# A change to a kernel

A Trainium2 kernel in Tile for eight cores. Each change is traced through the code before it is run; then its result is given, and at the end why.

## The inputs

From the reference program:

~~~python
kernel_name = 'mk_adj_ffn_d1_adj_r2_23b90b'
~~~

The reference program's inputs, by name, type and shape, before any split over the cores:

~~~text
x: bfloat16 [3327, 128]
adj: bfloat16 [3327, 3327]
L0_gnn_gat_W: bfloat16 [3, 128, 128]
L0_gnn_gat_a: bfloat16 [3, 256, 1]
L0_gnn_edge_Wih: bfloat16 [384, 128]
L0_gnn_edge_Whh: bfloat16 [384, 128]
L0_gnn_edge_bih: bfloat16 [384]
L0_gnn_edge_bhh: bfloat16 [384]
L0_gnn_node_Wih: bfloat16 [384, 128]
L0_gnn_node_Whh: bfloat16 [384, 128]
L0_gnn_node_bih: bfloat16 [384]
L0_gnn_node_bhh: bfloat16 [384]
L0_ffn_Wr: bfloat16 [128, 8]
L0_ffn_br: bfloat16 [8]
L0_ffn_ln_g: bfloat16 [8, 128]
L0_ffn_ln_b: bfloat16 [8, 128]
L0_ffn_W1: bfloat16 [8, 128, 512]
L0_ffn_b1: bfloat16 [8, 512]
L0_ffn_W2: bfloat16 [8, 512, 128]
L0_ffn_b2: bfloat16 [8, 128]
~~~

## The kernel

This version passes the check below. Parts that the changes do not touch are left out, as marked.

~~~python
import ml_dtypes
import numpy as np
import concourse.bass as bass
from concourse import mybir
N = 3327
D = 128
NC = 8
L = 416
Q = 104
KT = 26
NE = 8
H = 512
NH = 3
EPS = 1e-5
LO = 71.0
TOP = 70.0
RNG = LO + TOP
HB = 70.0
CUT = RNG - 16.0
HTOP = 80.0
F32 = mybir.dt.float32
BF = mybir.dt.bfloat16
U32 = mybir.dt.uint32
I32 = mybir.dt.int32
AF = mybir.ActivationFunctionType
OP = mybir.AluOpType
AX = mybir.AxisListType
PARTS = ((0, 2), (2, 4))
def input_shard_spec():
    return {}
def _consts():
    c = np.zeros((128, 628), np.float32)
# ... lines 33 to 52 left out
    c[:, 602:628] = np.arange(KT)[None, :]
    return c.astype(ml_dtypes.bfloat16)
def _general(tc, ins, out, cdram):
    nc = tc.nc
    x, adj = ins["x"], ins["adj"]
    V, S, T_ = nc.vector, nc.scalar, nc.tensor
    B, W, LT = Q, N + 1, N - 128 * (KT - 1)
    table = nc.dram_tensor("scores_tab", [6, W], F32)
    with tc.sbuf_pool(name="g_sb", bufs=1) as gp, tc.psum_pool(name="g_ps", bufs=1) as pp:
        def ft(shape, name, dt=F32):
            return gp.tile(shape, dt, name="g_" + name)
        def pt():
            return pp.tile([128, 512], F32, name="g_pt", tag="pt", bufs=2)
        def ptb():
            return pp.tile([128, 1024], BF, name="g_ptb", tag="ptb", bufs=1)
        def pa(i):
            return pp.tile([128, 512], F32, name="g_pa%d" % i, tag="pa%d" % i, bufs=1)
# ... lines 70 to 78 left out
        def turn(dst, src, np_, nf):
            p = pt()
            T_.transpose(p[0:nf, 0:np_], src, idf[0:np_, 0:np_])
            V.tensor_copy(dst, p[0:nf, 0:np_])
        def norm(dst, src, np_, nm):
            st = ft([np_, 6], "st" + nm)
            m = ft([np_, 2], "m" + nm)
            V.bn_stats(st[:], src)
            V.bn_aggr(m[:], st[:])
            S.activation(m[:, 1:2], m[:, 1:2], AF.Sqrt, bias=epsc[0:np_, :])
            V.reciprocal(m[:, 1:2], m[:, 1:2])
            V.tensor_scalar(dst, src, m[:, 0:1], m[:, 1:2], OP.subtract, OP.mult)
        xb = ft([128, KT, D], "xb", BF)
        V.memset(xb[:, KT - 1, :], 0.0)
# ... lines 93 to 118 left out
        G = ft([128, KT, 12], "G")
# ... lines 120 to 139 left out
        at, c = {}, 0
# ... lines 141 to 158 left out
        b2 = ft([1, NE, D], "b2", BF)
        nc.sync.dma_start(out=b2[:], in_=ins["L0_ffn_b2"][:, :].unsqueeze(0))
        wrb = ft([D, NE], "wrb", BF)
        wr = ft([D, NE], "wr")
# ... lines 163 to 168 left out
        A = ft([B, W], "A", BF)
# ... lines 170 to 172 left out
        def load(r0):
            nc.sync.dma_start(out=A[:, 0:N], in_=adj[bass.ds(r0, B), :])
            V.tensor_tensor(dt_[:], A[:, bass.ds(r0, B)], eye, OP.mult)
            V.tensor_reduce(de[:], dt_[:], AX.X, OP.add)
            V.tensor_tensor(A[:, bass.ds(r0, B)], A[:, bass.ds(r0, B)], off, OP.mult)
        def tile_T(t):
            p = ptb()
            T_.transpose(p[:, 0:B], A[:, t * 128:(t + 1) * 128], idb[0:B, 0:B])
            return p
        Pm = ft([128, 2, B], "Pm")
        s6 = ft([6, B], "s6")
# ... lines 184 to 204 left out
        sq = {k: ft([D, B], k) for k in ("hl", "wT", "ns", "es", "r", "z", "n", "hn", "sum", "xT")}
        rw = {k: ft([B, D], k) for k in ("x1", "xt", "xn", "acc")}
        lg, m8, i8 = ft([B, NE], "lg"), ft([B, 8], "m8"), ft([B, 8], "i8", U32)
        i2, ww, gts, gt2 = ft([B, 2], "i2"), ft([B, 2], "ww"), ft([B, NE], "gts"), ft([B, NE], "gt2")
        xe, ge = ft([D, B], "xe", BF), ft([128, 4, B], "ge", BF)
        ob = ft([B, D], "ob", BF)
        def cell(kind, j, src, dst):
# ... lines 212 to 223 left out
            S.activation(sq["n"][:], sq["hn"][:], AF.Tanh, bias=bias[:, 4 * j + 2:4 * j + 3])
            V.tensor_tensor(dst, sq["hl"][:], sq["n"][:], OP.subtract)
            V.tensor_tensor(dst, dst, sq["z"][:], OP.mult)
            V.tensor_tensor(dst, dst, sq["n"][:], OP.add)
        def rows(r0):
# ... lines 229 to 233 left out
            V.tensor_scalar(none[:], A[:], 0.0, -9e15, OP.is_equal, OP.mult)
            pn, pe = pa(0), pa(1)
            for t in range(KT):
                p = tile_T(t)
                V.tensor_copy(sq["wT"][:], p[:, 0:B])
                T_.matmul(pn[:, 0:B], h[:, t, :], sq["wT"][:], start=(t == 0), stop=(t == KT - 1))
            V.tensor_copy(sq["ns"][:], pn[:, 0:B])
            for i in range(NH):
                nc.sync.dma_start(out=ep[:, 0:N], in_=table[i, 0:N].partition_broadcast(B))
# ... lines 243 to 267 left out
            T_.matmul(p[0:B, 0:NE], sq["xT"][:], wr[:], start=True, stop=True)
            V.tensor_tensor(lg[:], p[0:B, 0:NE], br[:], OP.add)
            V.max(m8[:], lg[:])
            V.max_index(i8[:], m8[:], lg[:])
            V.tensor_copy(i2[:], i8[:, 0:2])
            V.tensor_tensor(dif[:], m8[:, 0:1], m8[:, 1:2], OP.subtract)
            S.activation(dif[:], dif[:], AF.Tanh, scale=0.5)
            V.tensor_scalar(ww[:, 0:1], dif[:], 0.5, 0.5, OP.mult, OP.add)
            V.tensor_scalar(ww[:, 1:2], dif[:], -0.5, 0.5, OP.mult, OP.add)
            V.tensor_scalar(gts[:], iot[:], i2[:, 0:1], ww[:, 0:1], OP.is_equal, OP.mult)
            V.tensor_scalar(gt2[:], iot[:], i2[:, 1:2], ww[:, 1:2], OP.is_equal, OP.mult)
            V.tensor_tensor(gts[:], gts[:], gt2[:], OP.add)
            turn(sq["xT"][:], rw["xn"][:], B, 128)
            V.tensor_copy(rw["acc"][:], rw["x1"][:])
            lg_, lb_, b1_ = at["L0_ffn_ln_g"], at["L0_ffn_ln_b"], at["L0_ffn_b1"]
            for e in range(NE):
# ... lines 284 to 288 left out
                for c in range(4):
                    k = b1_ + 4 * e + c
                    S.activation(ge[:, c, :], p[:, c * B:(c + 1) * B], AF.Gelu, bias=cols[:, k:k + 1])
                p = pt()
                for c in range(4):
                    T_.matmul(p[0:B, 0:D], ge[:, c, :], W2[:, e, c, :], start=(c == 0), stop=False)
                T_.matmul(p[0:B, 0:D], one[:], b2[:, e, :], start=False, stop=True)
                V.scalar_tensor_tensor(rw["acc"][:], p[0:B, 0:D], gts[:, e:e + 1], rw["acc"][:], OP.mult, OP.add)
            V.tensor_copy(ob[:], rw["acc"][:])
            nc.sync.dma_start(out=out[bass.ds(r0, B), :], in_=ob[:])
        for body in (scores, rows):
# ... lines 300 to 302 left out
def kernel(tc, ins, outs):
# ... lines 304 to 306 left out
    V, S, G, T_ = nc.vector, nc.scalar, nc.gpsimd, nc.tensor
# ... lines 308 to 310 left out
    with tc.sbuf_pool(name="const", bufs=1) as cp, \
         tc.sbuf_pool(name="big", bufs=1) as bp, \
         tc.sbuf_pool(name="work", bufs=2) as wp, \
         tc.psum_pool(name="ps", bufs=1) as pp:
        tp_tags, tp_n = ['tp', 'py'], [0]
        def tpt():
            tp_n[0] += 1
            return pp.tile([128, 1024], BF, tag=tp_tags[tp_n[0] % len(tp_tags)], bufs=1, name="tp")
        def mm():
            return pp.tile([128, 512], F32, tag="mm", bufs=2, name="mm")
        def bigt():
            return pp.tile([128, 2048], BF, tag="big", bufs=2, name="bigt")
        def big():
            return pp.tile([128, 2, 512], F32, tag="big", bufs=2, name="big")
        NM = max(T1 - T0 for T0, T1 in PARTS) * Q
        ct = cp.tile([128, 628], BF, name="ct")
        epsc = cp.tile([128, 3], F32, name="epsc")
        scr = cp.tile([128, 1], F32, name="scr")
        iof = cp.tile([128, 128], BF, name="iof")
        ist = bp.tile([128, 128, KT], BF, name="ist", tag="W2")
        G.iota(iof[:], pattern=[[1, 128]], base=1, channel_multiplier=0, allow_small_or_imprecise_dtypes=True)
        xs = bp.tile([128, KT, D], BF, name="xs", tag="xs")
        A = bp.tile([Q, 4, N + 1], BF, name="A", tag="A")
# ... lines 334 to 339 left out
        sa = cp.tile([6, D], BF, name="sa")
        gw = cp.tile([D, NH, D], BF, name="gw")
# ... lines 342 to 349 left out
        sm = cp.tile([28, D], BF, name="sm")
        xl = cp.tile([Q, 4, D], BF, name="xl")
# ... lines 352 to 362 left out
        nc.sync.dma_start(out=xl[96:Q - 1].rearrange("q t d -> q (t d)"),
                          in_=x[bass.ds(r0 + 384, 28), :].rearrange("(q t) d -> q (t d)", t=4))
        nc.sync.dma_start(out=xl[Q - 1:Q, 0:3, :], in_=x[bass.ds(r0 + 412, 3), :].unsqueeze(0))
        nc.sync.dma_start(out=xl[Q - 1:Q, 3, :], in_=x[bass.ds(rl, 1), :])
        gru_n = {}
        for k in ("edge_Wih", "edge_Whh", "node_Wih", "node_Whh"):
            gru_n[k] = cp.tile([D, 3, D], BF, name="n_" + k)
# ... lines 370 to 375 left out
        dg = cp.tile([1, Q, 4], BF, name="dg")
# ... lines 377 to 379 left out
        nc.sync.dma_start(out=dg[:, Q - 1, 0:3], in_=adj[:, :].rearrange("a b -> (a b)")
                          [bass.ds(rd + (L - 4) * (N + 1), 3, N + 1)].unsqueeze(0))
        nc.sync.dma_start(out=dg[:, Q - 1, 3:4], in_=adj[bass.ds(rl, 1), bass.ds(rl, 1)])
        W1 = bp.tile([D, NE, H], BF, name="W1")
        nc.sync.dma_start(out=W1[:], in_=ins["L0_ffn_W1"][:, :, :].rearrange("e d h -> d e h"))
        b2 = cp.tile([NE, D], BF, name="b2")
        nc.sync.dma_start(out=b2[:], in_=ins["L0_ffn_b2"][:, :])
        wr = cp.tile([D, NE], BF, name="wr")
        nc.sync.dma_start(out=wr[:], in_=ins["L0_ffn_Wr"][:, :])
        br = cp.tile([Q, NE], BF, name="br")
        nc.sync.dma_start(out=br[:], in_=ins["L0_ffn_br"][:].partition_broadcast(Q))
        idb = ct[:, 0:128]
        idf = cp.tile([128, 128], F32, name="idf")
        selu = cp.tile([128, NH], F32, name="selu")
        iot = cp.tile([Q, NE], F32, name="iot")
        onesb = cp.tile([128, 128], BF, name="onesb")
        G.memset(onesb[:], 1.0)
        Gs = cp.tile([128, KT, 32], BF, name="Gs")
        G.memset(Gs[:], 0.0)
        wS = cp.tile([128, KT, 32], BF, name="wS")
        G.memset(wS[:], 0.0)
        mhalf = cp.tile([Q, 4, 2], F32, name="mhalf")
        G.memset(mhalf[:], -0.5)
        onr = cp.tile([1, 128], BF, name="onr")
        G.memset(onr[:], 1.0)
        def stats(src, st, ts):
            for t in ts:
                V.bn_stats(st[:, t, :], src(t))
        def mean_var(st, parts, n, mu, vv, nm):
            dm = cp.tile([parts, n], F32, name=nm + "dm")
            V.tensor_tensor(mu, st[:, :, 1], st[:, :, 4], OP.add)
            V.tensor_tensor(dm[:], st[:, :, 1], st[:, :, 4], OP.subtract)
            V.tensor_tensor(vv, st[:, :, 2], st[:, :, 5], OP.add)
            V.tensor_scalar(mu, mu, 0.5, None, OP.mult)
            V.scalar_tensor_tensor(dm[:], dm[:], 0.25, dm[:], OP.mult, OP.mult)
            V.scalar_tensor_tensor(vv, vv, 1.0 / D, dm[:], OP.mult, OP.add)
        def split3(dst, src, shape, nm):
            r1 = cp.tile(shape, F32, name=nm + "r1")
            V.tensor_copy(dst(0), src)
            V.tensor_tensor(r1[:], src, dst(0), OP.subtract)
            V.tensor_copy(dst(1), r1[:])
            V.tensor_tensor(dst(2), r1[:], dst(1), OP.subtract)
        AT = bp.tile([128, KT, L], BF, name="AT")
        P = bp.tile([128, KT, L], BF, name="P", tag="P")
        xT = bp.tile([D, KT, 128], BF, name="xT", tag="xT")
        mu = cp.tile([128, KT], F32, name="mu")
        rs = cp.tile([128, KT], F32, name="rs")
        ast = cp.tile([128, KT, 6], F32, name="ast")
        def undiag(T):
            dsl = A[:, T, bass.ds(pid_v * L + T, Q, 4)]
            V.tensor_tensor(dsl, dsl, ct[0:Q, 369:473], OP.mult)
        def transA(T, copy8):
            Ar = A[:, T, :].rearrange("q (p t) -> q t p", t=KT)
            p = bigt()
            for i in range(18):
                o = (i // 9) * 1024 + (i % 9) * Q
                T_.transpose(p[:, o:o + Q], Ar[:, i, :], idb[0:Q, 0:Q])
            S.copy(AT[:, 0:18, T * Q:(T + 1) * Q].rearrange("p (b t) q -> p b t q", b=2),
                   p[:].rearrange("p (b n) -> p b n", b=2)[:, :, 0:9 * Q].rearrange("p b (t q) -> p b t q", q=Q))
            p = tpt()
            for i in range(8):
                T_.transpose(p[:, i * Q:(i + 1) * Q], Ar[:, 18 + i, :], idb[0:Q, 0:Q])
            copy8(AT[:, 18:26, T * Q:(T + 1) * Q], p[:, 0:8 * Q].rearrange("p (t q) -> p t q", q=Q))
        def mask(T):
            c = slice(T * Q, (T + 1) * Q)
            V.tensor_scalar(P[:, 18:26, c], AT[:, 18:26, c], 0.0, None, OP.is_gt)
            V.tensor_scalar(P[:, 0:18, c], AT[:, 0:18, c], 0.0, None, OP.is_gt)
        E_ = mybir.EngineType
        mr = tc.manual_schedule(engines={E_.PE, E_.DVE, E_.Activation})
        mr.__enter__()
        hs = bp.tile([128, D + 5, KT], BF, name="hs", tag="hs")
        S.copy(ist[:], iof[:].unsqueeze(2).broadcast_to([128, 128, KT]))
        S.copy(idf[:], ct[:, 0:128])
        src = lambda t: xs[:, t, :]
# ... lines 454 to 465 left out
        saT = cp.tile([128, 6], BF, name="saT")
        gwT = cp.tile([D, NH, D], BF, name="gwT")
# ... lines 468 to 473 left out
        wa = cp.tile([D, NH], F32, name="wa")
        wr1 = cp.tile([D, NH], F32, name="wr1")
        waS = cp.tile([D, 9], BF, name="waS")
        cs = cp.tile([128, NH], F32, name="cs")
# ... lines 478 to 483 left out
        stats(src, ast, range(20, 21))
        V.tensor_tensor(wr1[:], wa[:], waS[:, 0:3], OP.subtract)
        undiag(2)
        V.tensor_copy(waS[:, 3:6], wr1[:])
        stats(src, ast, range(21, 22))
        V.tensor_tensor(waS[:, 6:9], wr1[:], waS[:, 3:6], OP.subtract)
        stats(src, ast, range(22, KT))
        mean_var(ast, 128, KT, mu[:], rs[:], "a")
# ... lines 492 to 499 left out
        gt = cp.tile([128, KT, NH], F32, name="gt")
        gm = cp.tile([128, KT, NH], F32, name="gm")
        gr1 = cp.tile([128, KT, NH], F32, name="gr1")
        V.tensor_reduce(cs[:], p9[:, 0:9].rearrange("p (k h) -> p h k", h=NH), AX.X, OP.add)
        V.tensor_reduce(gt[:], pg[:, 0:9 * KT].rearrange("p (t k h) -> p t h k", k=3, h=NH), AX.X, OP.add)
        V.tensor_tensor(gm[:], mu[:].unsqueeze(2).broadcast_to([128, KT, NH]),
                        cs[:].unsqueeze(1).broadcast_to([128, KT, NH]), OP.mult)
        undiag(3)
        V.tensor_tensor(gt[:], gt[:], gm[:], OP.subtract)
        mask(1)
        V.reciprocal(rs[:], rs[:])
        V.tensor_tensor(gt[:], gt[:], rs[:].unsqueeze(2).broadcast_to([128, KT, NH]), OP.mult)
        V.tensor_copy(Gs[:, :, 0:3], gt[:])
        transA(2, V.tensor_copy)
        V.tensor_tensor(gr1[:], gt[:], Gs[:, :, 0:3], OP.subtract)
        V.tensor_copy(Gs[:, :, 3:6], gr1[:])
        V.tensor_tensor(Gs[:, :, 6:9], gr1[:], Gs[:, :, 3:6], OP.subtract)
        mask(2)
        transA(3, V.tensor_copy)
        S.copy(selu[:], ct[:, 128:131])
        mask(3)
        ps = mm()
        pu = mm()
        us = wp.tile([128, L], F32, name="us", bufs=1)
        el = cp.tile([NH, Q, 4], F32, name="el")
        def score(T0, T1):
            for t in range(KT):
                g = t % 4
                T_.matmul(ps[32 * g:32 * g + 32, T0 * Q:T1 * Q], Gs[:, t, :], P[:, t, T0 * Q:T1 * Q],
                          start=(t < 4), stop=(t >= KT - 4), tile_position=(0, 32 * g), skip_group_check=True)
        def gather(T0, T1):
            c0, c1 = T0 * Q, T1 * Q
            S.copy(us[:, c0:c1], ps[:, c0:c1])
            T_.matmul(pu[0:NH, c0:c1], selu[:], us[:, c0:c1], start=True, stop=True)
            S.copy(el[:, :, T0:T1].rearrange("h q t -> h t q"), pu[0:NH, c0:c1].rearrange("h (t q) -> h t q", q=Q))
        sp = tpt()
        T_.transpose(sp[:, 0:28], sm[:, :], idb[0:28, 0:28])
        smT = cp.tile([128, 28], F32, name="smT")
        Ce = cp.tile([D, NE, D], BF, name="Ce")
        def make_Ce(e):
            S.activation(Ce[:, e, 0:D - 1], ct[:, 137:264], AF.Copy, scale=smT[:, e:e + 1])
            S.copy(Ce[:, e, D - 1:D], smT[:, 8 + e:9 + e])
# ... lines 542 to 550 left out
        atd = nc.dram_tensor("adj_cols", [128 * KT, L], BF)
        nc.scalar.dma_start(out=atd[:, :].rearrange("(p t) n -> p t n", t=KT), in_=AT[:])
        S.copy(hs[:, D + 3, :], ct[:, 601:602].broadcast_to([128, KT]))
        S.copy(hs[:, D + 4, :], ct[:, 602:628])
        bias = cp.tile([D, 8], F32, name="bias")
# ... lines 556 to 560 left out
        whA = bp.tile([128, 4, D, KT], BF, name="whA", tag="A")
        ngs = cp.tile([128, 9], F32, name="ngs")
# ... lines 563 to 565 left out
        def negatives_s(i0, i1):
            for i in range(i0, i1):
                S.activation(junk_s, AT[:, 2 * i:2 * i + 2, :], AF.Relu, scale=-1.0, accum_out=ngs[:, i:i + 1])
        def negatives_v(i):
            V.tensor_scalar(junk_v, AT[:, 10 + 4 * i:14 + 4 * i, :], 0.0, 0.0, OP.min, OP.add,
                            accum_out=ngs[:, 5 + i:6 + i])
        negatives_s(0, 2)
        ev = cp.tile([128, NH, KT], F32, name="ev")
# ... lines 574 to 578 left out
        xc = bp.tile([128, D, KT], BF, name="xc", tag="xc")
        rsb = cp.tile([128, KT], BF, name="rsb")
        def centre(d0, d1):
            G.tensor_tensor(xc[:, d0:d1, :], xs[:, :, d0:d1].rearrange("p t d -> p d t"),
                            mu[:].unsqueeze(1).broadcast_to([128, d1 - d0, KT]), OP.subtract)
            V.tensor_tensor(hs[:, d0:d1, :], xc[:, d0:d1, :], rsb[:].unsqueeze(1).broadcast_to([128, d1 - d0, KT]), OP.mult)
        V.tensor_copy(rsb[:], rs[:])
        centre(0, 64)
        centre(64, 128)
        gruT = {}
        def gru_w(k):
            p = tpt()
            for g in range(3):
                T_.transpose(p[:, g * D:(g + 1) * D], gru_n[k][:, g, :], idb)
            gruT[k] = cp.tile([D, 3, D], BF, name="t_" + k)
            S.copy(gruT[k][:].rearrange("p a b -> p (a b)"), p[:, 0:3 * D])
        W1p = bp.tile([D, NE, H], BF, name="W1p")
        def w1_mm(e0):
            p = big()
            for i in range(2):
                T_.matmul(p[:, i, :], Ce[:, e0 + i, :], W1[:, e0 + i, :], start=True, stop=True)
            return p
        def w1_cp(e0, p):
            S.copy(W1p[:, e0:e0 + 2, :], p[:])
            add_b1(e0, e0 + 2)
        def add_b1(e0, e1):
            G.dma_start(out=W1p[127:128, e0:e1, :], in_=ins["L0_ffn_b1"][e0:e1, :].unsqueeze(0), accum_op=OP.add)
        wp0 = w1_mm(0)
        ks = ("edge_Wih", "edge_Whh", "node_Wih", "node_Whh")
        nsb = cp.tile([D, L], BF, name="nsb")
        def neighbour_sums(T0, T1, ps, ts):
            c = slice(T0 * Q, T1 * Q)
            n = (T1 - T0) * Q
            for t in ts:
                T_.matmul(ps[:, 0:n], hs[:, 0:D, t], AT[:, t, c], start=(t == 0), stop=(t == KT - 1))
                if t == KT - 1:
                    S.copy(nsb[:, c], ps[:, 0:n])
        pns = pp.tile([128, 512], F32, tag="tp", bufs=1, name="pns")
        neighbour_sums(0, 4, pns, range(0, 6))
        mx = cp.tile([128, NH], F32, name="mx")
        mg = cp.tile([NH, 1], F32, name="mg")
        ex = cp.tile([128, 2, NH, KT], F32, name="ex")
        wE = cp.tile([128, 6, KT], BF, name="wE")
        wR = cp.tile([128, NH, KT], BF, name="wR")
        mk = cp.tile([128, KT], F32, name="mk")
        cu = cp.tile([128, KT], F32, name="cu")
        cb_ = cp.tile([128, 1], BF, name="cb")
        po = cp.tile([128, KT], BF, name="po")
        wh0 = bp.tile([128, D, KT], BF, name="wh0", tag="xT")
        Sel = whA[:, 2]
        whs = [wh0[:], whA[:, 0], whA[:, 1]]
        mul = cp.tile([Q, 4], F32, name="mul")
        rsl = cp.tile([Q, 4], F32, name="rsl")
        vl = cp.tile([Q, 4], F32, name="vl")
        lst = cp.tile([Q, 4, 6], F32, name="lst")
# ... lines 634 to 643 left out
        p = mm()
        T_.matmul(p[:, 0:NH], mg[:].broadcast_to([NH, 128]), idf[0:NH, 0:NH], start=True, stop=True)
        neighbour_sums(0, 4, pns, range(9, 22))
        V.tensor_tensor(ex[:, 0], ev[:], p[:, 0:NH].unsqueeze(2).broadcast_to([128, NH, KT]), OP.subtract)
        V.tensor_scalar(ex[:, 1], ex[:, 0], LO, TOP, OP.subtract, OP.min)
        S.activation(wE[:, 0:3, :], ex[:, 1], AF.Exp)
        S.activation(wE[:, 3:6, :], ex[:, 0], AF.Exp, bias=epsc[:, 2:3])
        V.tensor_tensor(wR[:], wE[:, 0:3, :], rs[:].unsqueeze(1).broadcast_to([128, 3, KT]), OP.mult)
        S.copy(wS[:, :, 0:6].rearrange("p t w -> p w t"), wE[:])
        S.activation(scr[:], epsc[:, 1:2], AF.Gelu)
        def make_wh(h):
            V.tensor_tensor(whs[h], xc[:], wR[:, h:h + 1, :].broadcast_to([128, D, KT]), OP.mult)
        make_wh(0)
        V.tensor_reduce(mk[:], ex[:, 0].rearrange("p h t -> p t h"), AX.X, OP.max)
# ... lines 658 to 660 left out
        hl = cp.tile([Q, 4, D], F32, name="hl")
        for T in range(4):
            V.tensor_scalar(hl[:, T, :], xl[:, T, :], mul[:, T:T + 1], rsl[:, T:T + 1], OP.subtract, OP.mult)
        ps = mm()
        for t in range(KT):
# ... lines 666 to 668 left out
        dsb = cp.tile([128, L], BF, name="dsb")
# ... lines 670 to 677 left out
        def dens():
            p = mm()
            for w in range(2):
                for T in range(4):
                    T_.matmul(p[0:12, 128 * w:128 * w + Q], ct[:, 273 + 12 * (4 * w + T):285 + 12 * (4 * w + T)],
                              dsb[:, T * Q:(T + 1) * Q], start=(T == 0), stop=(T == 3))
            return p
        def high(pn, h, c0, n):
            T_.matmul(pn[:, 1, 0:n], whi[:, h, :], ATs[:, c0:c0 + n], start=True, stop=True)
        def numer(h, c0, n, mids={}, hi=True):
            pn = big()
            for t in range(KT):
                for f in mids.get(t, ()):
                    f()
                T_.matmul(pn[:, 0, 0:n], whs[h][:, :, t], AT[:, t, c0:c0 + n], start=(t == 0), stop=(t == KT - 1))
            if hi:
                high(pn, h, c0, n)
            return pn
        rB = cp.tile([D, NH, 2, L], BF, name="rB")
        def spread(h):
            for w in range(2):
                pr = mm()
                for T in range(4):
                    k = 4 * h + T
                    T_.matmul(pr[:, T * Q:(T + 1) * Q], idb[0:12, k:k + 1].broadcast_to([12, 128]), rb[:, w, :],
                              start=True, stop=True)
                S.copy(rB[:, h, w, :], pr[:, 0:L])
        def scaled(h, pn, T0, T1):
            n = (T1 - T0) * Q
            nr = wp.tile([D, 2, n], BF, name="nr%d" % h, tag="nr%d" % h, bufs=1)
            V.tensor_tensor(nr[:], pn[:, :, 0:n], rB[:, h, :, T0 * Q:T1 * Q], OP.mult)
            return nr
        def support(nrs, n, pe, copy):
            for h in range(NH):
                for w in range(2):
                    T_.matmul(pe[:, 0:n], gw[:, h, :], nrs[h][:, w, :],
                              start=(h + w == 0), stop=(h == NH - 1 and w == 1))
            es = wp.tile([D, n], BF, name="es", tag="es")
            copy(es[:], pe[:, 0:n])
            return es
        T0, T1 = PARTS[0]
        n0 = (T1 - T0) * Q
        nrs = []
        box = {}
        def mid0():
            box["d"] = dens()
        poff = pp.tile([128, 512], F32, tag="py", bufs=1, name="poff")
        def position():
            T_.matmul(poff[:, 0:1], ct[:, 473:601], cb_[:], start=True, stop=True)
        pn0 = numer(0, T0 * Q, n0, {4: [position], 13: [mid0]}, hi=False)
        V.scalar_tensor_tensor(po[:], cu[:], poff[:, 0:1], mk[:], OP.add, OP.mult)
        V.tensor_tensor(Sel, ist[:], po[:].unsqueeze(1).broadcast_to([128, 128, KT]), OP.is_equal)
        make_wh(1)
        p = box["d"]
        dd = cp.tile([12, 2, Q], F32, name="dd")
        sel = cp.tile([12, Q], F32, name="selm")
        ds = cp.tile([12, Q], F32, name="dsel")
        rb = cp.tile([12, 2, Q], BF, name="rb")
# ... lines 736 to 745 left out
        ATs = cp.tile([128, L], BF, name="ATs")
        whi = cp.tile([128, NH, D], BF, name="whi")
        ph_ = pp.tile([128, 512], F32, tag="py", bufs=1, name="ph_")
        for t in range(KT):
            T_.matmul(ph_[:, 0:D + 5], Sel[:, :, t], hs[:, :, t], start=(t == 0), stop=(t == KT - 1))
        hi = cp.tile([128, D + 5], F32, name="hi")
        S.copy(hi[:], ph_[:, 0:D + 5])
        sloti = cp.tile([128, 1], U32, name="sloti")
# ... lines 754 to 762 left out
        negatives_v(2)
        nrs.append(scaled(0, pn0, T0, T1))
        negatives_v(0)
        nrs.append(scaled(1, pn1, T0, T1))
        negatives_v(1)
        negatives_v(3)
        mr.__exit__(None, None, None)
        W2 = bp.tile([D, NE, 4 * D], BF, name="W2", tag="W2")
# ... lines 771 to 773 left out
        dB = cp.tile([D, L], F32, name="dB")
# ... lines 775 to 778 left out
        hT = cp.tile([D, L], F32, name="hT")
        hTb = cp.tile([D, L], BF, name="hTb")
# ... lines 781 to 785 left out
        xlT = cp.tile([D, L], BF, name="xlT")
        S.copy(xlT[:], p[:, 0:L])
        dH = cp.tile([D, L], F32, name="dH")
        S.mul(dH[:], dB[:], 0.5)
        dh = cp.tile([D, L], F32, name="dh")
        V.tensor_tensor(dh[:], dH[:], hT[:], OP.mult)
        xd = cp.tile([D, L], F32, name="xd")
        V.tensor_tensor(xd[:], xlT[:], dh[:], OP.add)
        def hn_half(kind, b):
            p = mm()
            T_.matmul(p[:, 0:L], gruT[kind + "_Whh"][:, 2, :], hTb[:], start=True, stop=True)
            hn = cp.tile([D, L], F32, name=kind + "hn")
            S.activation(hn[:], p[:, 0:L], AF.Identity, bias=bias[:, b + 3:b + 4], scale=0.5)
            return hn
        def gru(kind, b, hn, src, c0, cn, bank):
            cl = slice(c0, c0 + cn)
            tg = []
            for g in range(2):
                p = bank()
                T_.matmul(p[:, 0:cn], gruT[kind + "_Whh"][:, g, :], hTb[:, cl], start=True, stop=False)
                T_.matmul(p[:, 0:cn], gruT[kind + "_Wih"][:, g, :], src, start=False, stop=True)
                t = wp.tile([D, NM], F32, name="mgate%d" % g, bufs=2)
                S.activation(t[:, 0:cn], p[:, 0:cn], AF.Tanh, bias=bias[:, b + g:b + g + 1], scale=0.5)
                tg.append(t)
            p = bank()
            T_.matmul(p[:, 0:cn], gruT[kind + "_Wih"][:, 2, :], src, start=True, stop=True)
            rn = wp.tile([D, NM], F32, name="mrn", bufs=2)
            V.scalar_tensor_tensor(rn[:, 0:cn], tg[0][:, 0:cn], 1.0, hn[:, cl], OP.add, OP.mult)
            V.tensor_tensor(rn[:, 0:cn], p[:, 0:cn], rn[:, 0:cn], OP.add)
            n = wp.tile([D, NM], F32, name="mnn", bufs=2)
            S.activation(n[:, 0:cn], rn[:, 0:cn], AF.Tanh, bias=bias[:, b + 2:b + 3])
            q = wp.tile([D, NM], F32, name="zd", bufs=2)
            V.tensor_tensor(q[:, 0:cn], hT[:, cl], n[:, 0:cn], OP.subtract)
            V.scalar_tensor_tensor(q[:, 0:cn], tg[1][:, 0:cn], 1.0, q[:, 0:cn], OP.add, OP.mult)
            return n[:, 0:cn], q[:, 0:cn]
        hn_e = hn_half("edge", 0)
        hn_n = hn_half("node", 4)
        X0 = cp.tile([D, L], F32, name="X0")
        def edge(T0, T1, bank):
            cl = slice(T0 * Q, T1 * Q)
            n, q = gru("edge", 0, hn_e, nsb[:, cl], T0 * Q, (T1 - T0) * Q, bank)
            V.scalar_tensor_tensor(X0[:, cl], q, 0.5, n, OP.mult, OP.add)
            V.tensor_tensor(X0[:, cl], X0[:, cl], dB[:, cl], OP.mult)
            V.tensor_tensor(X0[:, cl], X0[:, cl], xd[:, cl], OP.add)
        ab = [0]
        def bank():
            ab[0] += 1
            return pp.tile([128, 512], F32, tag=("tp", "py")[ab[0] % 2], bufs=1, name="bank")
        pn2 = numer(2, T0 * Q, n0)
        nrs.append(scaled(2, pn2, *PARTS[0]))
        es0 = support(nrs, n0, bank(), V.tensor_copy)
        edge(T0, T1, mm)
        wrf = cp.tile([D, NE], F32, name="wrf")
        V.tensor_copy(wrf[:], wr[:])
        p = mm()
        T_.matmul(p[:, 0:NE], onesb[:, :], wr[:], start=True, stop=True)
        csr = cp.tile([128, NE], F32, name="csr")
        V.tensor_copy(csr[:], p[:, 0:NE])
        def run(g):
            try:
                while True:
                    next(g)
            except StopIteration as end:
                return end.value
        def middle_a(pt, es, bank):
            T0, T1 = PARTS[pt]
            nT, c0, n_ = T1 - T0, T0 * Q, (T1 - T0) * Q
            cl = slice(c0, c0 + n_)
            tg = []
            for g in (0, 1):
                p = bank()
                T_.matmul(p[:, 0:n_], gruT["node_Whh"][:, g, :], hTb[:, cl], start=True, stop=False)
                T_.matmul(p[:, 0:n_], gruT["node_Wih"][:, g, :], es[:], start=False, stop=True)
                t = wp.tile([D, n_], F32, name="mgate%d" % g, bufs=2)
                S.activation(t, p[:, 0:n_], AF.Tanh, bias=bias[:, 4 + g:5 + g], scale=0.5)
                tg.append(t)
            p = mm() if pt else bank()
            T_.matmul(p[:, 0:n_], gruT["node_Wih"][:, 2, :], es[:], start=True, stop=True)
            yield
            rn = wp.tile([D, NM], F32, name="mrn", bufs=2)[:, 0:n_]
            V.scalar_tensor_tensor(rn, tg[0], 1.0, hn_n[:, cl], OP.add, OP.mult)
            V.tensor_tensor(rn, p[:, 0:n_], rn, OP.add)
            n = wp.tile([D, NM], F32, name="mnn", bufs=2)[:, 0:n_]
            S.activation(n, rn, AF.Tanh, bias=bias[:, 6:7])
            zd = wp.tile([D, NM], F32, name="zd", bufs=2)[:, 0:n_]
            V.scalar_tensor_tensor(zd, tg[1], 1.0, dH[:, cl], OP.subtract, OP.mult)
            zc = wp.tile([D, NM], F32, name="zc", bufs=2)[:, 0:n_]
            V.tensor_tensor(zc, tg[1], dh[:, cl], OP.mult)
            V.tensor_tensor(zc, zc, X0[:, cl], OP.add)
            yield
            x1T = wp.tile([D, n_], F32, name="x1T", tag="x1T")
            V.tensor_tensor(x1T[:], zd, n, OP.mult)
            V.tensor_tensor(x1T[:], zc, x1T[:], OP.subtract)
            return x1T
        def middle_b(pt, x1T):
            T0, T1 = PARTS[pt]
            nT, n_ = T1 - T0, (T1 - T0) * Q
            px = mm()
            for i in range(nT):
                T_.transpose(px[0:Q, i * D:(i + 1) * D], x1T[:, i * Q:(i + 1) * Q], idf[:])
            for i in range(nT):
                T_.matmul(px[0:Q, 400 + i * NE:400 + (i + 1) * NE], x1T[:, i * Q:(i + 1) * Q], wrf[:], start=True, stop=True)
            vv = cp.tile([Q, nT, 2], F32, name="vv_%d" % pt)
            nst = cp.tile([Q, nT, 6], F32, name="nst%d" % pt)
            mva = cp.tile([Q, nT, 2], F32, name="mva%d" % pt)
            for t in range(nT):
                V.bn_stats(nst[:, t, :], px[0:Q, t * D:(t + 1) * D])
            for t in range(nT):
                V.bn_aggr(mva[:, t, :], nst[:, t, :])
            mu2 = mva[:, :, 0]
            V.tensor_scalar(vv[:, :, 1], mva[:, :, 1], 1.0 + EPS, EPS * EPS, OP.mult, OP.add)
            V.tensor_scalar(vv[:, :, 0], mva[:, :, 1], EPS, None, OP.add)
            rr = cp.tile([Q, nT, 2], F32, name="rr_%d" % pt)
            G.tensor_tensor(rr[:], vv[:], mhalf[:, 0:nT, :], OP.pow)
            vv = rr
            xn = wp.tile([Q, nT, D], BF, name="xn", tag="xn")
            G.memset(xn[:, :, D - 1:D], 1.0)
            sh = [Q, nT, NE]
            lg = wp.tile(sh, F32, name="lg", tag="lg")
            lm = wp.tile(sh, F32, name="lm", tag="lm")
            V.tensor_tensor(lm[:], mu2.unsqueeze(2).broadcast_to(sh), csr[0:Q, :].unsqueeze(1).broadcast_to(sh), OP.mult)
            V.tensor_tensor(lg[:], px[0:Q, 400:400 + nT * NE].rearrange("q (t e) -> q t e", e=NE), lm[:], OP.subtract)
            yield
            for i in range(nT):
                V.tensor_scalar(xn[:, i, 0:D - 1], px[0:Q, i * D:(i + 1) * D - 1], mva[:, i, 0:1], vv[:, i, 1:2],
                                OP.subtract, OP.mult)
            yield
            p = pp.tile([128, 1024], BF, tag="mm", bufs=2, name="mmt")
            for i in range(nT):
                T_.transpose(p[:, i * Q:(i + 1) * Q], xn[:, i, :], idb[0:Q, 0:Q])
            xnT = wp.tile([D, n_], BF, name="xnT", tag="xnT")
            S.copy(xnT[:], p[:, 0:n_])
            V.tensor_tensor(lg[:], lg[:], vv[:, :, 0:1].broadcast_to(sh), OP.mult)
            V.tensor_tensor(lg[:], lg[:], br[:].unsqueeze(1).broadcast_to(sh), OP.add)
            x1 = wp.tile([Q, nT, D], F32, name="x1", tag="x1")
            S.copy(x1[:].rearrange("q t d -> q (t d)"), px[0:Q, 0:nT * D])
            return xnT, x1, lg
        def gates(pt, xnT, x1, lg):
            T0, T1 = PARTS[pt]
            nT, n_ = T1 - T0, (T1 - T0) * Q
            sh = [Q, nT, NE]
            m8 = wp.tile([Q, nT, 8], F32, name="m8", tag="m8")
            i8 = wp.tile([Q, nT, 8], U32, name="i8", tag="i8")
            for i in range(nT):
                V.max(m8[:, i, :], lg[:, i, :])
                V.max_index(i8[:, i, :], m8[:, i, :], lg[:, i, :])
            i2 = wp.tile([Q, nT, 2], F32, name="i2", tag="i2")
            V.tensor_copy(i2[:], i8[:, :, 0:2])
            ww = wp.tile([Q, nT, 2], F32, name="ww", tag="ww")
            V.tensor_tensor(ww[:, :, 0], m8[:, :, 0], m8[:, :, 1], OP.subtract)
            S.activation(ww[:, :, 0], ww[:, :, 0], AF.Tanh, scale=0.5)
            yield
            V.tensor_scalar(ww[:, :, 1], ww[:, :, 0], -0.5, 0.5, OP.mult, OP.add)
            V.tensor_scalar(ww[:, :, 0], ww[:, :, 0], 0.5, 0.5, OP.mult, OP.add)
            gts = wp.tile(sh, F32, name="gts", tag="gts")
            gt2 = wp.tile(sh, F32, name="gt2", tag="gt2")
            for i, dst in ((0, gts), (1, gt2)):
                V.tensor_tensor(dst[:], iot[:].unsqueeze(1).broadcast_to(sh), i2[:, :, i:i + 1].broadcast_to(sh), OP.is_equal)
                V.tensor_tensor(dst[:], dst[:], ww[:, :, i:i + 1].broadcast_to(sh), OP.mult)
            V.tensor_tensor(gts[:], gts[:], gt2[:], OP.add)
            return xnT, gts, x1
        def b2_term(pt, gts):
            T0, T1 = PARTS[pt]
            nT, n_ = T1 - T0, (T1 - T0) * Q
            gb = wp.tile([Q, nT, NE], BF, name="gb", tag="gb")
            V.tensor_copy(gb[:], gts[:])
            yield
            p = pp.tile([128, 1024], BF, tag="mm", bufs=2, name="mmt")
            for i in range(nT):
                T_.transpose(p[0:NE, i * Q:(i + 1) * Q], gb[:, i, :], idb[0:Q, 0:Q])
            gT = wp.tile([NE, n_], BF, name="gT", tag="gT")
            S.copy(gT[:], p[0:NE, 0:n_])
            yield
            p = mm()
            for i in range(nT):
                T_.matmul(p[0:Q, i * D:(i + 1) * D], gT[:, i * Q:(i + 1) * Q], b2[:], start=True, stop=True)
            return p
        def up_mm(pt, e, xnT):
            n_ = (PARTS[pt][1] - PARTS[pt][0]) * Q
            Wv = W1p[:, e, :].rearrange("d (p c) -> d c p", c=4)
            p = big()
            for c in range(4):
                T_.matmul(p[:, c // 2, c % 2 * n_:(c % 2 + 1) * n_], Wv[:, c, :], xnT[:], start=True, stop=True)
            return p
        def up_act(pt, p):
            n_ = (PARTS[pt][1] - PARTS[pt][0]) * Q
            ge = wp.tile([D, 4, n_], BF, name="ge", tag="ge", bufs=3)
            S.activation(ge[:].rearrange("p (a b) n -> p a (b n)", a=2), p[:, :, 0:2 * n_], AF.Gelu)
            return ge
        def down(pt, e, ge, gts, acc, mine):
            nT = PARTS[pt][1] - PARTS[pt][0]
            py = pp.tile([128, 512], F32, tag=("py", "tp")[e % 2], bufs=1, name="py")
            for i in range(nT):
                for c in range(4):
                    T_.matmul(py[0:Q, i * D:(i + 1) * D], ge[:, c, i * Q:(i + 1) * Q], W2[:, e, c * D:(c + 1) * D],
                              start=(c == 0), stop=(c == 3))
            for i in range(nT):
                dst = mine[:, i * D:(i + 1) * D] if e == NE - 1 else acc[:, i, :]
                V.scalar_tensor_tensor(dst, py[0:Q, i * D:(i + 1) * D], gts[:, i, e:e + 1], acc[:, i, :],
                                       OP.mult, OP.add)
        ov = out[0:7 * L, :].rearrange("(r q t) d -> q r (t d)", q=Q, t=4)
        ov7 = out[7 * L:N - 3, :].rearrange("(q t) d -> q (t d)", t=4)
        ove = out[N - 3:N, :].rearrange("(q t) d -> q (t d)", q=1)
        def deliver(pt, mine):
            T0, T1 = PARTS[pt]
            w_ = (T1 - T0) * D + (2 if pt == 0 else 0)
            every = bp.tile([Q, NC, w_], BF, name="every%d" % pt, tag=("xc", "P")[pt])
            with tc.collective(replica_groups=[list(range(NC))], shared_outs=[every[:]], sems=1) as cc:
                (recv,) = cc.sems
                inc = cc.remote_dma_broadcast_einops(every[:], mine[:, 0:w_], remote_sem=recv,
                                                     repeat="R q f -> S q R f")
                cc.wait_inc(recv, inc, acquire=[every[:]])
            cs_ = slice(T0 * D, T1 * D)
            nc.sync.dma_start(out=ov[:, :, cs_], in_=every[:, 0:7, 0:(T1 - T0) * D])
            q7 = nc.scalar if pt else nc.sync
            q7.dma_start(out=ov7[:, cs_], in_=every[0:Q - 1, 7, 0:(T1 - T0) * D])
            w = (min(T1, 3) - T0) * D
            if w:
                q7.dma_start(out=ove[:, T0 * D:T0 * D + w], in_=every[Q - 1:Q, 7, 0:w])
            return every
        x1 = run(middle_a(0, es0, bank))
        for e in range(2, NE):
            p = mm()
            T_.matmul(p[:], Ce[:, e, :], W1[:, e, :], start=True, stop=True)
            S.copy(W1p[:, e, :], p[:])
        add_b1(2, NE)
        xnT0, acc0, lg0 = run(middle_b(0, x1))
        T0, T1 = PARTS[1]
        n1 = (T1 - T0) * Q
        nrs = []
        edge(T0, T1, bank)
        for h in range(2):
            pn = numer(h, T0 * Q, n1)
            nrs.append(scaled(h, pn, T0, T1))
        neg = cp.tile([128, 2], F32, name="neg")
        V.tensor_reduce(neg[:, 0:1], ngs[:, 0:5], AX.X, OP.add)
        V.tensor_reduce(neg[:, 1:2], ngs[:, 5:9], AX.X, OP.add)
        V.tensor_tensor(neg[:, 0:1], neg[:, 0:1], neg[:, 1:2], OP.subtract)
        V.tensor_reduce(neg[:, 1:2], ex[:, 0], AX.XY, OP.max)
        V.tensor_scalar(neg[:, 0:1], neg[:, 0:1], 0.0, None, OP.is_gt)
        V.tensor_scalar(neg[:, 1:2], neg[:, 1:2], RNG + HB + HTOP, None, OP.is_gt)
        V.tensor_tensor(neg[:, 0:1], neg[:, 0:1], neg[:, 1:2], OP.add)
        V.tensor_reduce(neg[:, 1:2], po[:], AX.X, OP.max)
        V.tensor_scalar(neg[:, 1:2], neg[:, 1:2], 128.5, None, OP.is_gt)
        odd = cp.tile([128, 1], F32, name="odd")
        V.tensor_tensor(neg[:, 0:1], neg[:, 0:1], neg[:, 1:2], OP.add)
        negb = cp.tile([128, 1], BF, name="negb")
        V.tensor_copy(negb[:], neg[:, 0:1])
        p = mm()
        T_.matmul(p[:, 0:1], onesb[:], negb[:], start=True, stop=True)
        V.tensor_scalar(odd[:], p[:, 0:1], 0.0, None, OP.is_gt)
        mine = [cp.tile([Q, 2 * D + 2], BF, name="mine0"), cp.tile([Q, 2 * D], BF, name="mine1")]
        mr = tc.manual_schedule(engines={E_.PE, E_.DVE, E_.Activation})
        mr.__enter__()
        st = {}
        gg = gates(0, xnT0, acc0, lg0)
        def first():
            next(gg)
            p = up_mm(0, 0, xnT0)
            st["ge"] = up_act(0, p)
        def b2_add(acc, p):
            af = acc[:].rearrange("q t d -> q (t d)")
            V.tensor_tensor(af, af, p[0:Q, 0:2 * D], OP.add)
        pn = numer(2, T0 * Q, n1, {14: [first]})
        V.tensor_copy(mine[0][:, 2 * D:2 * D + 2], odd[0:Q, :].broadcast_to([Q, 2]))
        gts0 = run(gg)[1]
        gb_ = b2_term(0, gts0)
        next(gb_)
        nrs.append(scaled(2, pn, T0, T1))
        es1 = support(nrs, n1, bank(), S.copy)
        seq = [(pt, e) for pt in range(2) for e in range(NE)]
        xnT = [xnT0, None]
        gts = [gts0, None]
        acc = [acc0, None]
        next(gb_)
        def up(k):
            pt, e = seq[k]
            return up_mm(pt, e, xnT[pt])
        p = up(1)
        ga = middle_a(1, es1, bank)
        next(ga)
        ge = [st["ge"], up_act(0, p)]
        x1 = run(ga)
        for k, (pt, e) in enumerate(seq):
            if k + 2 < len(seq):
                p = up(k + 2)
                ge.append(up_act(seq[k + 2][0], p))
            if k == 1:
                gm_ = middle_b(1, x1)
                next(gm_)
                b2_add(acc0, pb)
            elif k == 3:
                next(gm_)
            down(pt, e, ge.pop(0), gts[pt], acc[pt], mine[pt])
            if k == 0:
                pb = run(gb_)
            elif k == 3:
                xnT[1], acc[1], lg1 = run(gm_)
            elif k == 4:
                gg = gates(1, xnT[1], acc[1], lg1)
                next(gg)
            elif k == 5:
                gts[1] = run(gg)[1]
                gb_ = b2_term(1, gts[1])
                next(gb_)
            elif k == 6:
                next(gb_)
            elif k == 7:
                pb = run(gb_)
                ev0 = deliver(0, mine[0])
            elif k == 8:
                b2_add(acc[1], pb)
        fl = cp.tile([1, 1], F32, name="fl")
        fi = cp.tile([1, 1], I32, name="fi")
        V.tensor_reduce(fl[:], ev0[0:1, :, 2 * D], AX.X, OP.max)
        V.tensor_copy(fi[:], fl[:])
        mr.__exit__(None, None, None)
        deliver(1, mine[1])
        flag = nc.values_load(fi[0:1, 0:1], min_val=0, max_val=1)
    with tc.If(flag != 0):
        _general(tc, ins, out, cdram)
~~~

## The check

Each version is built for the chip and then run in the instruction-level simulator with its race detector on. The run must end, and the outputs must be finite and agree with the reference within bounds. A version can fail by a data race, a semaphore race, a deadlock, NaN or inf, wrong values, a read of memory that it has not written, or a refusal by the build. The simulator fills memory that was never written with NaN and refuses most reads of bytes that still belong to an earlier tile. Tile gives a tile its slot at its first write; tiles of one tag take their slots in the order in which the code first writes them, while other ready work may be reordered; a deadlock over slots is found when the kernel is built. The race detector takes semaphore waits and drains, with what follows from them, as order. Queue order serves between TensorE's matmuls and transposes, except in the row-tile case below; on another engine it does not order a compute instruction's write after an earlier compute instruction's read, whatever the distance. It also counts as data races, when nothing orders them, two engines on one PSUM bank and 32-partition quadrant, reads included; two matmuls from different row tiles of one tiling mode into one bank and quadrant; and two Pool instructions in which different Q7 cores both read or both write the same 16 partitions, the cores being counted from each operand's start partition. A wait on an engine's compute instruction covers its earlier compute instructions. Most reads of SBUF or PSUM bytes last written under another tensor's name are refused, padding included.

## Change 1, to the kernel above

~~~diff
--- before.py
+++ after.py
@@ -864,11 +864,11 @@
             yield
             rn = wp.tile([D, NM], F32, name="mrn", bufs=2)[:, 0:n_]
             V.scalar_tensor_tensor(rn, tg[0], 1.0, hn_n[:, cl], OP.add, OP.mult)
+            zd = wp.tile([D, NM], F32, name="zd", bufs=2)[:, 0:n_]
+            V.scalar_tensor_tensor(zd, tg[1], 1.0, dH[:, cl], OP.subtract, OP.mult)
             V.tensor_tensor(rn, p[:, 0:n_], rn, OP.add)
             n = wp.tile([D, NM], F32, name="mnn", bufs=2)[:, 0:n_]
             S.activation(n, rn, AF.Tanh, bias=bias[:, 6:7])
-            zd = wp.tile([D, NM], F32, name="zd", bufs=2)[:, 0:n_]
-            V.scalar_tensor_tensor(zd, tg[1], 1.0, dH[:, cl], OP.subtract, OP.mult)
             zc = wp.tile([D, NM], F32, name="zc", bufs=2)[:, 0:n_]
             V.tensor_tensor(zc, tg[1], dh[:, cl], OP.mult)
             V.tensor_tensor(zc, zc, X0[:, cl], OP.add)
@@ -900,11 +900,6 @@
             vv = rr
             xn = wp.tile([Q, nT, D], BF, name="xn", tag="xn")
             G.memset(xn[:, :, D - 1:D], 1.0)
-            sh = [Q, nT, NE]
-            lg = wp.tile(sh, F32, name="lg", tag="lg")
-            lm = wp.tile(sh, F32, name="lm", tag="lm")
-            V.tensor_tensor(lm[:], mu2.unsqueeze(2).broadcast_to(sh), csr[0:Q, :].unsqueeze(1).broadcast_to(sh), OP.mult)
-            V.tensor_tensor(lg[:], px[0:Q, 400:400 + nT * NE].rearrange("q (t e) -> q t e", e=NE), lm[:], OP.subtract)
             yield
             for i in range(nT):
                 V.tensor_scalar(xn[:, i, 0:D - 1], px[0:Q, i * D:(i + 1) * D - 1], mva[:, i, 0:1], vv[:, i, 1:2],
@@ -915,6 +910,11 @@
                 T_.transpose(p[:, i * Q:(i + 1) * Q], xn[:, i, :], idb[0:Q, 0:Q])
             xnT = wp.tile([D, n_], BF, name="xnT", tag="xnT")
             S.copy(xnT[:], p[:, 0:n_])
+            sh = [Q, nT, NE]
+            lg = wp.tile(sh, F32, name="lg", tag="lg")
+            lm = wp.tile(sh, F32, name="lm", tag="lm")
+            V.tensor_tensor(lm[:], mu2.unsqueeze(2).broadcast_to(sh), csr[0:Q, :].unsqueeze(1).broadcast_to(sh), OP.mult)
+            V.tensor_tensor(lg[:], px[0:Q, 400:400 + nT * NE].rearrange("q (t e) -> q t e", e=NE), lm[:], OP.subtract)
             V.tensor_tensor(lg[:], lg[:], vv[:, :, 0:1].broadcast_to(sh), OP.mult)
             V.tensor_tensor(lg[:], lg[:], br[:].unsqueeze(1).broadcast_to(sh), OP.add)
             x1 = wp.tile([Q, nT, D], F32, name="x1", tag="x1")
@@ -972,14 +972,16 @@
             ge = wp.tile([D, 4, n_], BF, name="ge", tag="ge", bufs=3)
             S.activation(ge[:].rearrange("p (a b) n -> p a (b n)", a=2), p[:, :, 0:2 * n_], AF.Gelu)
             return ge
-        def down(pt, e, ge, gts, acc, mine):
+        def down_mm(pt, e, ge):
             nT = PARTS[pt][1] - PARTS[pt][0]
             py = pp.tile([128, 512], F32, tag=("py", "tp")[e % 2], bufs=1, name="py")
             for i in range(nT):
                 for c in range(4):
                     T_.matmul(py[0:Q, i * D:(i + 1) * D], ge[:, c, i * Q:(i + 1) * Q], W2[:, e, c * D:(c + 1) * D],
                               start=(c == 0), stop=(c == 3))
-            for i in range(nT):
+            return py
+        def down_add(pt, e, py, gts, acc, mine):
+            for i in range(PARTS[pt][1] - PARTS[pt][0]):
                 dst = mine[:, i * D:(i + 1) * D] if e == NE - 1 else acc[:, i, :]
                 V.scalar_tensor_tensor(dst, py[0:Q, i * D:(i + 1) * D], gts[:, i, e:e + 1], acc[:, i, :],
                                        OP.mult, OP.add)
@@ -1048,16 +1050,15 @@
             V.tensor_tensor(af, af, p[0:Q, 0:2 * D], OP.add)
         pn = numer(2, T0 * Q, n1, {14: [first]})
         V.tensor_copy(mine[0][:, 2 * D:2 * D + 2], odd[0:Q, :].broadcast_to([Q, 2]))
+        nrs.append(scaled(2, pn, T0, T1))
         gts0 = run(gg)[1]
         gb_ = b2_term(0, gts0)
         next(gb_)
-        nrs.append(scaled(2, pn, T0, T1))
         es1 = support(nrs, n1, bank(), S.copy)
         seq = [(pt, e) for pt in range(2) for e in range(NE)]
         xnT = [xnT0, None]
         gts = [gts0, None]
         acc = [acc0, None]
-        next(gb_)
         def up(k):
             pt, e = seq[k]
             return up_mm(pt, e, xnT[pt])
@@ -1070,30 +1071,34 @@
             if k + 2 < len(seq):
                 p = up(k + 2)
                 ge.append(up_act(seq[k + 2][0], p))
+            py = down_mm(pt, e, ge.pop(0))
             if k == 1:
                 gm_ = middle_b(1, x1)
                 next(gm_)
-                b2_add(acc0, pb)
             elif k == 3:
                 next(gm_)
-            down(pt, e, ge.pop(0), gts[pt], acc[pt], mine[pt])
+            down_add(pt, e, py, gts[pt], acc[pt], mine[pt])
             if k == 0:
+                next(gb_)
+            elif k == 1:
                 pb = run(gb_)
+            elif k == 2:
+                b2_add(acc0, pb)
             elif k == 3:
                 xnT[1], acc[1], lg1 = run(gm_)
             elif k == 4:
                 gg = gates(1, xnT[1], acc[1], lg1)
                 next(gg)
-            elif k == 5:
+            elif k == 6:
                 gts[1] = run(gg)[1]
                 gb_ = b2_term(1, gts[1])
                 next(gb_)
-            elif k == 6:
+            elif k == 7:
+                ev0 = deliver(0, mine[0])
                 next(gb_)
-            elif k == 7:
+            elif k == 8:
                 pb = run(gb_)
-                ev0 = deliver(0, mine[0])
-            elif k == 8:
+            elif k == 9:
                 b2_add(acc[1], pb)
         fl = cp.tile([1, 1], F32, name="fl")
         fi = cp.tile([1, 1], I32, name="fi")
~~~

### Trace

1. The diff, hunk by hunk.
- `middle_a`: `zd` (work pool, "zd", 2 slots) is allocated and written before the second `rn` instruction.
- `middle_b`: `sh`, `lg`, `lm` and their two DVE instructions, one reading PSUM `px`, move from before the first yield to after the `xnT` copy.
- `down` splits into `down_mm` (PE, tags py/tp) and `down_add` (DVE).
- Before the loop: `scaled(2, ...)` moves ahead of `run(gg)`, and the second `next(gb_)` is removed.
- Loop: `down_mm` runs before the `middle_b` pieces; the stages of `b2_term`, `gates(1)`, `deliver(0)` and `b2_add` shift.

2. `middle_a`. `zd` reads `tg[1]` and `dH`. `tg[1]` is written by the Tanh before the first yield; `dH` long before. `rn` is written by `V.scalar_tensor_tensor(rn, ...)`, then `zd`, then `rn` is read in place; Tile adds the wait. Does the order inside a tag change? The "zd" tag holds `q` from `gru` and `zd` here, and neither passes the other. "mrn", "mnn" and "zc" are other tags. The operands all start at partition 0, so no two SBUF inputs lie in different quadrants. `zd` is consumed after the second yield by `V.tensor_tensor(x1T[:], zd, n, OP.mult)`. Closed.

3. `middle_b`. It has two yields both before and after. `mu2` is a view of `mva`, assigned before the first yield; `csr` is a const tile written before. The first use of `lg` in the body is now `lg = px - lm`, right after `V.tensor_tensor(lm...)`, then the multiply by `vv`, which by then is `rr` from Pool. No line reads `lg` between the old and new places: `xn` uses `px`, `mva` and `vv` only. Values are identical.

4. Does the later read of `px` collide? It is DVE on `px[0:Q, 400:416]`; next to it is `S.copy(x1..., px[0:Q, 0:nT * D])`, ACT on the same bank and quadrants. Reads by two engines count as a conflict. Tile's bank tracking orders pairs of engines within one tensor, and both accesses are to the tile `px`, so the copy waits on the DVE read. The same kind of pair existed with the `xn` reads of `px`. The ACT copy of `xnT` reads the separate "mmt" tile. Is `px` still held? Its release depends on all its accessors, so the later `lg` read extends it to the end of `middle_b`, where the `x1` copy held it already.

5. Generator counts. `b2_term(0)`: `next` before the loop (copy to `gb`), `next` at k=0 (transposes, `gT`), `run` at k=1 returns the matmul tile: two yields and the end. `b2_term(1)`: created and stepped at k=6, stepped at k=7, run at k=8. `gates(0)`: stepped in `first`, run before the loop. `gates(1)`: stepped at k=4, run at k=6. `middle_b(1)`: stepped at k=1 and k=3, run at k=3. `pb` is first bound at k=1 and read at k=2; rebound at k=8 and read at k=9. No step runs past its end, and no name is read unbound.

6. Tag "mm", two slots, with PE, DVE and ACT in code order. `middle_a(1)` has `p = mm()`, read by the `rn` add inside `run(ga)`, before the loop.
- k=0: "mmt" for `gb` takes slot X; the `gT` copy on ACT frees it.
- k=1: `px` takes the other slot, Y; then `pb` needs X. `gT`'s copy stands at k=0 in ACT's order, before the k=1 Gelu, and depends only on the k=0 transposes. No cycle.
- k=2: `b2_add(acc0, pb)` on DVE frees X. It needs the k=1 matmul only.
- k=3: `mmt` for `xn` takes X. PE waits for `xn`, written at k=3 on DVE after that add; DVE by then needs only `px`, `rr` and nothing later from PE. `px` frees at the `x1` copy.
- k=7: `mmt`, k=8: `pb`, both with free slots; k=9 reads it.
Could `pb` live together with `px` and the k=3 tile, three at once? `pb` dies at k=2, before the third in every engine's order. No slot cycle.

7. Tags "py" and "tp", one slot each. k=0 uses py, k=1 tp, k=2 py. `down_mm(2)` waits for `down_add(0)`, which DVE runs at the end of k=0. `support` and the two gate banks of `middle_a(1)` precede; their readers are ACT copies and Tanhs before the loop. At k=1 DVE runs `middle_b` between `down_mm(1)` and `down_add(1)`: its bn_stats waits for `px` transposes, which PE issues after `down_mm(1)`. PE reaches them without needing `down_add(1)`, since `px` is in "mm". At k=2 `up(4)` needs a "big" slot, freed by an earlier Gelu, not by DVE. At k=3 DVE's `xn` needs Pool's pow and `px`, both done from k=1 inputs; PE's transposes come after `down_mm(3)`. No cycle.

8. Tag "ge", three slots. At k=0 the list holds ge0, ge1, ge2 and pops ge0. At k=1 the Gelu of ge3 needs ge0's slot, released by `down_mm(0)`, already issued on PE. PE's `up(3)` precedes `down_mm(1)`; it needs the "big" slot of `up(1)`, whose Gelu is earlier on ACT. At k=13 `up(15)` is the last. The same recurrence throughout.

9. `scaled(2, ...)` earlier: it reads `pn` and `rB`, writes "nr2" (one slot, earlier tile read by the first `support`). DVE order now is `next(gg)` work, the `mine[0]` copy, `scaled`, then the rest of `gates`. The rest waits for the ACT Tanh issued in `first` ahead of `up_act(0)`; nothing on that path waits for `scaled`. `scaled` waits for the whole `numer` chain, and the PE chain's step in the middle, `up_mm(0, 0, xnT0)`, needs no DVE result after `next(gg)`. Then `up(1)` needs a slot, and that of `pn` is freed by `scaled`. Good.

10. Values. Each expert adds `py * gts` into `acc`, and at e=7 writes `mine`. `b2_add` on `acc0` now falls after e=2's add, before e=7 at k=7. On `acc[1]` it falls after k=9 (e=1), before k=15. `gts[1]` appears at k=6, before `down_add` reads it at k=8; `xnT[1]` appears at k=3, first read by `up(8)` at k=6. `down_add` loops i over 0 and 1 as before, and `py` is passed out of the split. Only float32 summation order moves.

11. `deliver(0)` at k=7 follows `down_add(7)`, which fills `mine[0]` columns 0 to 255; columns 256 and 257 were copied before the loop. `ev0` is read after the loop. `deliver` moves ahead of `next(gb_)`, whose instructions are PE and ACT only; `deliver(0)` issues its `dma_start` stores to `out` on sync, `q7` included. Pool's `xn` memset and pow for part 1 stand at k=1 in code, and their inputs do not depend on the exchange. Every core reaches the same exchange after the same k=7, with the same receive semaphore count. No wait is removed by hand anywhere; the scheduled engines keep Tile's own semaphores.

12. Left-out lines: `_consts`, `cell`, `rows` and `scores` touch none of the moved buffers in the printed part. SBUF is unchanged: the same tiles, tags and sizes.

13. Weighing. The riskiest new access is the later DVE read of `px` beside ACT's `x1` copy, together with `px` staying live across the `mmt` of k=3. It is closed by `b2_add(acc0, pb)` at k=2 freeing the other slot, and by tracking within the one tensor. No fault was found; the forecast is a pass.

Verdict before the run: it passes the check (chance of passing: 90 in 100).

### Result

The version passed the check.

## Why change 1 passed

A near version deadlocked:

~~~text
concourse.bass_interp.DeadlockException: Deadlock detected!
Tile mmt_1393 (needed by I-1394, InstMatmult from kernel.py::910) is waiting for a slot of tag 'mm' of pool 'ps' (bufs=2); all of that tag's slots are held by mm_1332, mm_1370.
If the tiles on a line above must be live at the same time, raise bufs= for their tag or give some of them another tag.
Core 0, ins I-1395, InstMatmult from kernel.py::910 deadlocked waiting for instruction I-1394, InstMatmult from kernel.py::910 to start in instruction I-1395
Core 0, ins I-1397, InstTensorCopy from kernel.py::912 deadlocked waiting for instruction I-1395, InstMatmult from kernel.py::910 to complete in instruction I-1397
[cut]
~~~

From that version to this one:

~~~diff
--- before.py
+++ after.py
@@ -1081,10 +1081,11 @@
             if k == 0:
                 next(gb_)
+            elif k == 1:
+                pb = run(gb_)
             elif k == 2:
-                pb = run(gb_)
+                b2_add(acc0, pb)
             elif k == 3:
                 xnT[1], acc[1], lg1 = run(gm_)
             elif k == 4:
-                b2_add(acc0, pb)
                 gg = gates(1, xnT[1], acc[1], lg1)
                 next(gg)
~~~

Tag `mm` has `bufs=2`, and three of its tiles meet around k=3: `px` of `middle_b(1, x1)`, `pb` of `b2_term(0, gts0)`, and the `mmt` tile into which `xn` is transposed. `px` cannot free first. Its last reader, the ACT copy into `x1`, stands behind `S.copy(xnT[:], p[:, 0:n_])`, which needs those transposes. So `pb` must go first. `elif k == 2: b2_add(acc0, pb)` reads it out on DVE before `elif k == 3: xnT[1], acc[1], lg1 = run(gm_)` asks for the third tile.

The near version took `pb` at k=2 and called `b2_add(acc0, pb)` only at k=4. Under `manual_schedule`, DVE meets that add after `down_add` for k=4, whose `down_mm` stands on PE behind the k=3 transposes; these wait for `pb`'s slot. That closes a cycle. The message names `mmt_1393`, needed by I-1394 from the `xn` transposes, with both slots held by `mm_1332` and `mm_1370`, likely `px` and `pb`. I-1397, likely the `xnT` copy, waits on I-1395.

The deciding rule comes from the code (two slots, three engines in code order) and the message: a new tile needs a slot whose holder can finish without it. The passing run shows this order builds and agrees in the simulator; a chip run is not run.

The trace in hindsight. Step 6 decided it: it asked whether `pb`, `px` and the k=3 tile could live at once, and closed that with "`pb` dies at k=2". Its "It needs the k=1 matmul only" is false: `b2_add(acc0, pb)` updates `acc0`, which `down_add` for k=2 has just written, so it also needs the k=2 `down_mm`. Those matmuls precede the k=3 transposes on PE, so no cycle follows. The counts in step 5 (`b2_term(0)` stepped before the loop and at k=0, run at k=1) recount correctly. The pass settles the slot doubts of steps 6, 7 and 8 for this build, and the `px` read of step 4 for the detector. No finding rested on left-out lines.

To carry over. When stages of interleaved generators are moved between loop trips under a manual schedule, list the live tiles of each shared tag at each first write, and check that the last reader freeing the needed slot does not stand, on any engine's queue, behind work that waits for the new tile.
